# A change to a kernel

A Trainium2 kernel in raw Bass. Each change is traced through the code before it is run; then its result is given, and at the end why.

## The inputs

From the reference program:

~~~python
kernel_name = 'mk_conv_preact_d2_conv_nchw192_665ca9'
~~~

The reference program's inputs, by name, type and shape:

~~~text
x: float32 [16, 192, 32, 32]
L0_conv_ln_w: float32 [192]
L0_conv_ln_b: float32 [192]
L0_conv_w_up: float32 [192, 768]
L0_conv_b_up: float32 [768]
L0_conv_conv_k: float32 [384, 4]
L0_conv_conv_b: float32 [384]
L0_conv_w_q: float32 [384, 384]
L0_conv_w_k: float32 [384, 384]
L0_conv_w_i: float32 [1152, 12]
L0_conv_b_i: float32 [12]
L0_conv_w_f: float32 [1152, 12]
L0_conv_b_f: float32 [12]
L0_conv_skip: float32 [384]
L0_conv_mh_w: float32 [384]
L0_conv_mh_b: float32 [384]
L0_conv_w_down: float32 [384, 192]
L0_conv_b_down: float32 [192]
L0_conv_w_lin: float32 [192, 192]
L0_conv_b_lin: float32 [192]
L0_conv_conv2_w: float32 [192, 192, 3, 3]
L0_conv_conv2_b: float32 [192]
L0_conv_bn_g: float32 [192]
L0_conv_bn_b: float32 [192]
L1_conv_norm1_w: float32 [192]
L1_conv_norm1_b: float32 [192]
L1_conv_in_proj_w: float32 [902, 192]
L1_conv_conv_w: float32 [512, 4]
L1_conv_conv_b: float32 [512]
L1_conv_dt_bias: float32 [6]
L1_conv_A_log: float32 [6]
L1_conv_D_skip: float32 [6]
L1_conv_ssm_norm_w: float32 [384]
L1_conv_out_proj_w: float32 [192, 384]
L1_conv_norm2_w: float32 [192]
L1_conv_norm2_b: float32 [192]
L1_conv_ffn_w1: float32 [384, 192]
L1_conv_ffn_b1: float32 [384]
L1_conv_ffn_w2: float32 [192, 384]
L1_conv_ffn_b2: float32 [192]
~~~

## The kernel

This version passes the check below. Parts that the changes do not touch are left out, as marked.

~~~python
from contextlib import ExitStack
import concourse.bass as bass
from concourse import mybir
F32 = mybir.dt.float32
BF16 = mybir.dt.bfloat16
ALU = mybir.AluOpType
ACT = mybir.ActivationFunctionType
AX = mybir.AxisListType.X
B, C, HW = 16, 192, 32
T = HW * HW
CH = C // 2
INNER = 2 * C
G3 = INNER // 128
NT = T // 512
L = 128
NCH = T // L
# ... lines 17 to 30 left out
CONSTS = {"ident": 128, "causal": 128, "block": 4 * V0, "group": CH, "mean": CH, "expand": 3 * 128,
# ... lines 32 to 34 left out
    at, out = 0, {}
# ... lines 36 to 43 left out
class Signal:
    def __init__(self, sem, per_image, unit=1):
        self.sem, self.per_image, self.unit = sem, per_image, unit
    def at(self, image, count):
        return (image * self.per_image + count) * self.unit
def later(image):
    return not (isinstance(image, int) and image == 0)
class Own:
    def __init__(self, sem):
        self.sem, self.count, self.per_image, self.image, self.before = sem, 0, 0, 0, 0
    def start(self, image):
        if isinstance(image, int) and image == 0:
            self.before = self.count
            self.count = 0
            return
        assert self.per_image in (0, self.count)
        self.per_image = self.count
        self.image, self.count = image, 0
    def step(self):
        self.count += 1
        return 1
    def value(self):
        return self.before + self.image * self.per_image + self.count
def over_images(eng, own, body, after=None, first=2):
# ... lines 68 to 79 left out
def layer0(nc, ctx, d, shared):
    def sb(name, shape, dt=F32):
        return ctx.enter_context(nc.sbuf_tensor(name, shape, dt))
    def signal(name, per_image, unit=1):
        return Signal(ctx.enter_context(nc.semaphore(name)), per_image, unit)
    bank = shared["bank"]
# ... lines 86 to 98 left out
    XG = sb("XG", [CH, 2, T])
# ... lines 100 to 103 left out
    SQ = arena[0:CH, 0:2 * T].rearrange("p (c t) -> p c t", c=2)
    RS = arena[0:CH, 2 * T:3 * T]
# ... lines 106 to 118 left out
    XA = sb("XA", [128, G3, T])
# ... lines 120 to 129 left out
    TI = sb("TI", [128, NH0 * V0])
    TC = sb("TC", [128, NH0 * V0])
    sm = sb("sm", [128, 4, NCH * NH0])
    TZ = sb("TZ", [128, 512])
    YP = sb("YP", [CH, 2, HW + 2, HW + 2])
    YC = sb("YC", [CH, 2, T])
    identb = sb("identb", [128, 128], BF16)
    maskb = sb("maskb", [128, HG, L], BF16)
    a_sel = sb("a_sel", [96, G3, HG * L], BF16)
    b_sel = sb("b_sel", [96, NH0, 128], BF16)
    ident, block, group, mean_w = (cst(n) for n in ("ident", "block", "group", "mean"))
    block_all = block.unsqueeze(1).broadcast_to([128, G3, HG * V0])
    expand = cst("expand")[0:12, :].rearrange("p (g m) -> p g m", g=G3)
    reset = cst("reset")[0:12, :]
    x_loaded = signal("x_loaded", 1, 16)
    gn_stats = signal("gn_stats", 1)
    gn_mean = signal("gn_mean", 1)
    gn_dev = signal("gn_dev", 1)
    gn_var = signal("gn_var", 1)
# ... lines 149 to 157 stand in the diff
    h_ready = signal("h_ready", 4)
    up_mm = signal("up_mm", 16)
    up_evac = signal("up_evac", 16)
    vt_mm = signal("vt_mm", NCH)
    vt_evac = signal("vt_evac", NCH)
    conv_done = signal("conv_done", G3)
    xa_ready = signal("xa_ready", G3)
    qk_mm = signal("qk_mm", 12)
    q_evac = signal("q_evac", 6)
    k_evac = signal("k_evac", 6)
    u_ready = signal("u_ready", G3)
    rx_ready = signal("rx_ready", 1)
    gate_mm = signal("gate_mm", 2)
    gate_evac = signal("gate_evac", 1)
    row_i = signal("row_i", 1)
    row_ab = signal("row_ab", 2)
    row_gx = signal("row_gx", 1)
    part_cast = signal("part_cast", 3)
    part_left = signal("part_left", 2)
# ... lines 177 to 213 left out
    span = lambda n: slice(n * 512, (n + 1) * 512)
# ... lines 215 to 219 left out
    def _(sp):
# ... lines 221 to 233 left out
        for dst, src in loads:
            sp.dma_start(dst, src).then_inc(setup_loaded.sem, 16)
# ... lines 236 to 240 left out
        def body(i):
            if later(i):
                sp.wait_ge(xg_ready.sem, xg_ready.at(i - 1, 2))
# ... lines 244 to 249 left out
    def _(pool):
# ... lines 251 to 260 left out
        def body(i):
# ... lines 262 to 264 left out
            nc.gpsimd.tensor_tensor(X2[:, :, :], X2[:, :, :], XG[:, :, :], ALU.add).then_inc(rx_ready.sem, 1)
# ... lines 266 to 270 left out
            for c in range(NCH):
                for g in range(G3):
# ... lines 273 to 281 left out
                    if j in (5, 8, 11):
                        t = (j - 5) // 3
                        nc.gpsimd.tensor_scalar(XA[:, t, :], XA[:, t, :], w128("skip", t), w128("mh_b", t),
                                                ALU.mult, ALU.add).then_inc(u_ready.sem, 1)
# ... lines 286 to 297 left out
    def _(pe):
        mm = nc.tensor.matmul
        pe.wait_ge(setup_loaded.sem, 13 * 16)
        for c in range(G3):
            for k in range(2 * G3):
                last = mm(bank[0][:, 44 * c:44 * c + 44], WT[:, k, c * 128:(c + 1) * 128], Wg[:, k, :],
# ... lines 304 to 306 left out
        def conv3(i, g, part):
# ... lines 308 to 311 left out
            for k in range(9):
                rhs = YP[:, c, n * 16 + k // 3:n * 16 + k // 3 + 16, k % 3:k % 3 + HW]
                last = mm(bank[g][0:CH, :], Wc3[:, c, k, m * CH:(m + 1) * CH], rhs,
                          start=(c == 0 and k == 0), stop=(c == 1 and k == 8))
            if part == 1:
                last.then_inc(c3_mm.sem, 1)
        def body(i, conv=True, rest=True):
            has_conv = conv and not (isinstance(i, int) and i == 0)
            if has_conv:
                conv3(i - 1, 0, 0)
            if rest:
                pe.wait_ge(gn_stats.sem, gn_stats.at(i, 1))
                if later(i):
                    pe.wait_ge(hT_evac.sem, hT_evac.at(i - 1, 6))
                mm(bank[6][0:CH, 0:4], group[0:CH, :], gs[:, :, 0:2], start=True, stop=True).then_inc(gn_mean.sem, 1)
            if has_conv:
                conv3(i - 1, 0, 1)
            if rest:
                pe.wait_ge(gn_dev.sem, gn_dev.at(i, 1))
                mm(bank[6][0:CH, 8:10], group[0:CH, :], gs[:, :, 2], start=True, stop=True).then_inc(gn_var.sem, 1)
            if has_conv:
# ... lines 333 to 354 stand in the diff
            if has_conv:
                if later(i):
                    pe.wait_ge(c3_evac.sem, c3_evac.at(i - 1, 2))
            if later(i):
                pe.wait_ge(y_done.sem, y_done.at(i - 1, 4))
            pe.wait_ge(h_ready.sem, h_ready.at(i, 4))
            for u in range(16):
                m, n = u // 2, u % 2
                if has_conv and u == 2:
                    pe.wait_ge(c3_evac.sem, c3_evac.at(i - 1, 3))
                if u >= 4:
                    pe.wait_ge(up_evac.sem, up_evac.at(i, u - 3))
                for c in range(2):
                    if m < 6:
                        last = mm(bank[u % 4][:, :], Wup[:, c, m * 128:(m + 1) * 128], H[:, c, span(n)],
                                  start=(c == 0), stop=(c == 1))
                    else:
                        last = mm(bank[u % 4][0:CH, :], Wlin[:, c, (m - 6) * CH:(m - 5) * CH], XG[:, c, span(n)],
                                  start=(c == 0), stop=(c == 1))
                last.then_inc(up_mm.sem, 1)
# ... lines 375 to 385 left out
            for n in range(NT):
                for c in range(2 * G3):
                    w, src = (c, XA[:, c, span(n)]) if c < G3 else (
                        G3 + c, XIN[:, c - G3, PAD + n * 512:PAD + (n + 1) * 512])
                    last = mm(bank[n][0:44, :], Wg[:, w, :], src, start=(c == 0), stop=(c == 2 * G3 - 1))
                last.then_inc(gate_mm.sem, 1)
            for w in range(12):
# ... lines 393 to 399 left out
                for c in range(G3):
                    last = mm(bank[(w + 2) % 4][:, :], W[:, c, m * 128:(m + 1) * 128], XA[:, c, span(n)],
# ... lines 402 to 406 left out
            for k in range(2):
                p = slice(32 * k, 32 * k + NH0)
                for c in range(NCH):
                    last = mm(bank[4 + 2 * k][:, NH0 * c:NH0 * c + NH0], GW[p, chunk(c)], ident[p, p],
                              start=True, stop=True)
                last.then_inc(gw_mm.sem, 1)
            for g in range(G3):
                last = mm(bank[5][:, NCH * g:NCH * g + NCH], expand[:, g, :], GW[0:12, L - 1::L],
# ... lines 415 to 425 left out
            def scores(j):
# ... lines 427 to 434 left out
                mm(bank[j % 2][:, :], K[:, g, chunk(c)], QBD[:, j % 2, :, :], start=True, stop=True)
                e = bank[2 + j % 2]
                mm(e[:, :], identb[:, :], maskb[:, :, :], start=True, stop=False)
                mm(e[:, :], AB3[:, 0, chunk(c)], a_sel[:, g, :], start=False, stop=False)
                for h in range(HG):
                    last = mm(e[:, h * L:(h + 1) * L], b_sel[:, HG * g + h, :], AB3[:, 1, chunk(c)],
                              start=False, stop=(h == HG - 1))
                last.then_inc(se_mm.sem, 1)
            def outputs(j):
# ... lines 444 to 447 left out
                for h in range(HG):
                    o = (HG * g + h) * V0
                    last = mm(bank[6][:, o:o + V0], PB[:, j % 2, h * L:(h + 1) * L], VE[:, c, o:o + V0],
                              start=True, stop=True)
                last.then_inc(o_mm.sem, 1)
            def inter(c):
# ... lines 454 to 456 left out
                for g in range(G3):
                    o = g * HG * V0
                    last = mm(bank[5][:, o:o + HG * V0], Q[:, g, chunk(c)], ST[:, o:o + HG * V0], start=True, stop=True)
                last.then_inc(inter_mm.sem, 1)
            def state(c):
# ... lines 462 to 464 left out
                for g in range(G3):
                    o = g * HG * V0
                    last = mm(bank[4][:, o:o + HG * V0], KT[:, c % 2, 128 * g:128 * g + 128],
# ... lines 468 to 513 left out
            for w in range(4):
# ... lines 515 to 518 left out
                for c in range(G3):
                    last = mm(bank[w][0:CH, :], Wdown[:, c, m * CH:(m + 1) * CH], ZS[:, c, span(n)],
# ... lines 521 to 524 left out
    def _(act):
# ... lines 526 to 537 left out
        def body(i, rest=True):
# ... lines 539 to 543 left out
            for n in range(NT):
                act.wait_ge(d_ready.sem, d_ready.at(i, n + 1))
                A(SQ[:, :, span(n)], H[:, :, span(n)], ACT.Square).then_inc(sq_ready.sem, 1)
                if n == 0 and has_conv:
                    conv_out(i - 1, 0)
            for n in range(NT):
                act.wait_ge(var_mm.sem, var_mm.at(i, n + 1))
                A(RS[:, span(n)], bank[6 + n][0:CH, :], ACT.Ln, bias=eps[0:CH, 0:1]).then_inc(own_a.sem, own_a.step())
            act.wait_ge(own_a.sem, own_a.value())
            for n in range(NT):
                A(RS[:, span(n)], RS[:, span(n)], ACT.Exp, scale=-0.5).then_inc(rs_ready.sem, 1)
            if has_conv:
                conv_out(i - 1, 1)
            for n in range(NT):
# ... lines 558 to 587 left out
            for n in range(NT):
# ... lines 589 to 649 left out
    def _(dve):
        V = nc.vector
# ... lines 652 to 663 left out
        def body(i, rest=True):
# ... lines 665 to 670 left out
            for c in range(2):
                for n in range(NT):
                    V.bn_stats(gst[:, c, 6 * n:6 * n + 6], X[:, c, span(n)]).then_inc(own_v.sem, own_v.step())
            dve.wait_ge(own_v.sem, own_v.value())
            V.memset(gs[:, 0, 3:4], 0.0).then_inc(own_v.sem, own_v.step())
            V.bn_aggr(gs[:, 0, 0:2], gst[:, 0, :]).then_inc(own_v.sem, own_v.step())
            V.bn_aggr(gs[:, 1, 0:2], gst[:, 1, :]).then_inc(gn_stats.sem, 1)
            dve.wait_ge(gn_mean.sem, gn_mean.at(i, 1))
            V.tensor_copy(gs[:, :, 6:8], bank[6][0:CH, 0:4].rearrange("p (c s) -> p c s", c=2)).then_inc(own_v.sem, own_v.step())
            dve.wait_ge(own_v.sem, own_v.value())
            V.tensor_tensor(gs[:, :, 2], gs[:, :, 0], gs[:, :, 6], ALU.subtract).then_inc(own_v.sem, own_v.step())
            dve.wait_ge(own_v.sem, own_v.value())
            V.tensor_tensor(gs[:, :, 2], gs[:, :, 2], gs[:, :, 2], ALU.mult).then_inc(gn_dev.sem, 1)
            dve.wait_ge(gn_var.sem, gn_var.at(i, 1))
            V.scalar_tensor_tensor(gs[:, :, 3], bank[6][0:CH, 8:10], GN_EPS, gs[:, :, 7],
                                   ALU.add, ALU.add).then_inc(gn_sum.sem, 1)
            dve.wait_ge(gn_rstd.sem, gn_rstd.at(i, 1))
            if later(i):
                dve.wait_ge(rx_ready.sem, rx_ready.at(i - 1, 1))
# ... lines 690 to 701 stand in the diff
                dve.wait_ge(rs_ready.sem, rs_ready.at(i, n + 1))
                V.tensor_tensor(H[:, :, span(n)], H[:, :, span(n)],
                                RS[:, span(n)].unsqueeze(1).broadcast_to([CH, 2, 512]), ALU.mult).then_inc(hn_ready.sem, 1)
            if has_conv:
                batch_stats(i - 1, 1)
                batch_stats(i - 1, 2)
            dve.wait_ge(hn_ready.sem, hn_ready.at(i, 2))
            V.memset(XIN[:, :, 0:PAD], 0.0).then_inc(own_v.sem, own_v.step())
            dve.wait_ge(own_v.sem, own_v.value())
            if later(i):
                dve.wait_ge(hT_evac.sem, hT_evac.at(i - 1, 6))
            for g in range(G3):
                dve.wait_ge(up_evac.sem, up_evac.at(i, 2 * g + 2))
                if g == 0:
                    if later(i):
                        dve.wait_ge(ho_ready.sem, ho_ready.at(i - 1, 6))
                V.tensor_scalar(XA[:, g, :], XIN[:, g, 0:T], w128("conv_k", 4 * g), w128("conv_b", g),
                                ALU.mult, ALU.add).then_inc(own_v.sem, own_v.step())
                for t in range(1, TAPS):
                    dve.wait_ge(own_v.sem, own_v.value())
                    ins = V.scalar_tensor_tensor(
                        XA[:, g, :], XIN[:, g, t:t + T], w128("conv_k", 4 * g + t), XA[:, g, :], ALU.mult, ALU.add)
# ... lines 724 to 731 left out
            V.tensor_tensor_scan(R[:, 2, :], reset, R[:, 3, :], 0.0, ALU.mult, ALU.add).then_inc(own_v.sem, own_v.step())
            V.memset(MX[:, 0:1], 0.0).then_inc(own_v.sem, own_v.step())
            V.tensor_tensor_scan(MX[:, 1:1 + T], R[:, 3, :], R[:, 1, :], 0.0, ALU.add, ALU.max).then_inc(own_v.sem, own_v.step())
# ... lines 735 to 740 left out
            V.tensor_tensor(by_chunk(R[:, 0, :]), by_chunk(AB[0:12, 1, :]), spread(MX[:, 0:T:L]), ALU.add).then_inc(own_v.sem, own_v.step())
            V.tensor_tensor(by_chunk(R[:, 3, :]), by_chunk(AB[0:12, 0, :]),
                            spread(AB[0:12, 1, L - 1::L]), ALU.add).then_inc(row_gx.sem, 1)
# ... lines 744 to 761 left out
            def state(c):
# ... lines 763 to 773 left out
                for g in range(G3):
                    o = slice(g * HG * V0, (g + 1) * HG * V0)
                    ins = V.scalar_tensor_tensor(ST[:, o], ST[:, o], DEC[:, g, c:c + 1], TC[:, o], ALU.mult, ALU.add)
# ... lines 777 to 784 left out
            def total(c):
# ... lines 786 to 789 left out
                else:
                    dve.wait_ge(inter_used.sem, inter_used.at(i, c))
                    V.tensor_tensor(out, bank[6][:, 0:NH0 * V0], TI[:, :], ALU.add).then_inc(num_done.sem, 1)
# ... lines 793 to 798 left out
            def center(k):
# ... lines 800 to 807 left out
                V.scalar_tensor_tensor(dd, sm[:, 1, at].unsqueeze(2).broadcast_to([128, n, DH0]),
                                       -1.0 / DH0, num[:, :, 0:DH0], ALU.mult, ALU.add).then_inc(dd_ready.sem, 1)
            def spread_of(k):
# ... lines 811 to 814 left out
                V.scalar_tensor_tensor(sm[:, 2, at], sm[:, 1, at], 1.0 / DH0, sm[:, 0, at],
                                       ALU.mult, ALU.add).then_inc(arg_ready.sem, 1)
# ... lines 817 to 821 left out
            def gate(half, tiles=range(G3)):
                dve.wait_ge(u_ready.sem, u_ready.at(i, 3))
                for g in tiles:
# ... lines 825 to 827 left out
                    V.scalar_tensor_tensor(TZ[:, :], bank[hT_bank[half * G3 + g]][:, :], w128("mh_w", g),
                                           XA[:, g, span(half)], ALU.mult, ALU.add).then_inc(hT_evac.sem, 1)
# ... lines 830 to 869 left out
            for w in range(4):
                n, m = w // 2, w % 2
                dve.wait_ge(down_mm.sem, down_mm.at(i, w + 1))
                V.scalar_tensor_tensor(
                    YP[:, m, 1 + 16 * n:17 + 16 * n, 1:1 + HW], bank[w][0:CH, :].rearrange("p (r s) -> p r s", s=HW),
                    w96("b_down", m), X2[:, m, span(n)].rearrange("p (r s) -> p r s", s=HW), ALU.add, ALU.add).then_inc(y_done.sem, 1)
        over_images(dve, own_v, body, lambda i: body(i, rest=False))
def layer1(nc, ctx, d, shared, out):
    def sb(name, shape, dt=F32):
        return ctx.enter_context(nc.sbuf_tensor(name, shape, dt))
    def signal(name, per_image, unit=1):
        return Signal(ctx.enter_context(nc.semaphore(name)), per_image, unit)
    bank = shared["bank"]
# ... lines 883 to 897 left out
    XG = sb("m_XG", [CH, 2, T])
# ... lines 899 to 901 left out
    XF = sb("XF", [CH, 2, T])
# ... lines 903 to 925 left out
    YT = sb("YT", [128, NCH, INNER])
# ... lines 927 to 931 left out
    OUT = sb("OUT", [CH, 2, T])
# ... lines 933 to 937 left out
    H2, RS2, SQ2 = halves(yt[0:CH, 0:2 * T]), yt[0:CH, 2 * T:3 * T], OUT
    F = GC
    sel = yt[0:96, 0:NH1 * (L + 128)]
    ident, group, mean_w = (cst(n) for n in ("ident", "group", "mean"))
    pick = cst("pick1")[0:64 + NH1, :]
    reset = cst("reset")[0:NH1, :]
    loaded = signal("m_loaded", 0, 16)
    setup = signal("m_setup", 0)
    n_setup = 11
    y_loaded = signal("y_loaded", 1, 16)
    x_loaded = signal("m_x_loaded", 1, 16)
    y_scaled = signal("y_scaled", 2)
    y_leaky = signal("y_leaky", 1)
    x1_ready = signal("x1_ready", 1)
    gn_stats = signal("m_gn_stats", 1)
    gn_mean = signal("m_gn_mean", 1)
    gn_dev = signal("m_gn_dev", 1)
    gn_var = signal("m_gn_var", 1)
    gn_sum = signal("m_gn_sum", 1)
# ... lines 957 to 963 stand in the diff
    hr_ready = signal("hr_ready", 1)
    ht_ready = signal("ht_ready", NCH)
    u_stored = signal("u_stored", 2, 16)
    u_loaded = signal("u_loaded", 1, 16)
    in_mm = signal("in_mm", 18)
    in_evac = signal("in_evac", 18)
    conv_done = signal("m_conv_done", XBC_T)
    xs_ready = signal("xs_ready", 5)
    row_sp = signal("row_sp", 1)
    cu_ready = signal("cu_ready", 1)
    part_cast = signal("m_part_cast", 3)
    part_left = signal("m_part_left", 2)
    row_w = signal("row_w", 1)
    row_we = signal("row_we", 1)
    g_ready = signal("g_ready", 2)
    w_ready = signal("w_ready", 1)
    dg_ready = signal("dg_ready", 1)
    gw_mm = signal("m_gw_mm", 2)
    gt_ready = signal("m_gt_ready", 2)
# ... lines 983 to 1003 left out
    gT_mm = signal("gT_mm", NCH)
    gT_evac = signal("gT_evac", NCH)
    out_mm = signal("out_mm", 4)
    xf_ready = signal("xf_ready", 4)
# ... lines 1008 to 1025 left out
    span = lambda n: slice(n * 512, (n + 1) * 512)
# ... lines 1027 to 1029 left out
    has_back = lambda k: not (isinstance(k, int) and k < 2)
# ... lines 1031 to 1036 left out
    def _(sp):
# ... lines 1038 to 1045 left out
        for dst, src in loads:
            sp.dma_start(dst, src).then_inc(loaded.sem, 16)
# ... lines 1048 to 1051 left out
        def body(k, front=True):
# ... lines 1053 to 1059 left out
            if has_back(k):
# ... lines 1061 to 1073 left out
    def _(pool):
# ... lines 1075 to 1084 left out
        def body(k, front=True):
            i = k - 1
            if has_back(k):
                pool.wait_ge(ln2["var"].sem, ln2["var"].at(k - 2, 2))
                pool.wait_ge(xx_ready.sem, xx_ready.at(k - 2, 4))
                nc.gpsimd.tensor_tensor(OUT[:, :, :], XX[:, :, :], ffn_bias, ALU.add).then_inc(xx_moved.sem, 1)
            if has_main(k):
                if has_back(k):
                    pool.wait_ge(xx_moved.sem, xx_moved.at(k - 2, 1))
                pool.wait_ge(xg_ready.sem, xg_ready.at(i, 2))
                nc.gpsimd.tensor_tensor(XX[:, :, :], X1[:, :, :], XG[:, :, :], ALU.add).then_inc(xs_added.sem, 1)
            if front:
# ... lines 1097 to 1100 left out
                nc.gpsimd.tensor_tensor(X1[:, :, :], Y0[:, :, :], XL, ALU.add).then_inc(x1_ready.sem, 1)
# ... lines 1102 to 1122 left out
                    pool.wait_ge(hv_ready.sem, hv_ready.at(k, 1))
                    rsqrt(hmv[:, :, 3], hmv[:, :, 2]).then_inc(hr_ready.sem, 1)
                pool.wait_ge(xw_ready.sem, xw_ready.at(i, c + 1))
                nc.gpsimd.tensor_tensor(x, x, by_head(w128("D", 0, NH1)), ALU.mult).then_inc(xu_ready.sem, 1)
                if c >= 1:
                    if c == 1:
                        pool.wait_ge(o_used.sem, o_used.at(i, 1))
                    else:
                        pool.wait_ge(y_summed.sem, y_summed.at(i, c - 1))
                    nc.gpsimd.tensor_tensor(YT[:, c - 1, :], YT[:, c - 1, :], ZT[:, c - 1, :], ALU.mult).then_inc(y_gated.sem, 1)
                if c >= 2:
                    reciprocal(c - 2)
            reciprocal(NCH - 2)
            reciprocal(NCH - 1)
        over_images(pool, None, body, lambda k: body(k, False), first=3)
        pool.wait_ge(ln2["var"].sem, ln2["var"].at(B - 1, 2))
        pool.wait_ge(xx_ready.sem, xx_ready.at(B - 1, 4))
        nc.gpsimd.tensor_tensor(OUT[:, :, :], XX[:, :, :], ffn_bias, ALU.add).then_inc(xx_moved.sem, 1)
    @block_ctx.tensor
    def _(pe):
# ... lines 1143 to 1155 stand in the diff
                m, n = w // 2, w % 2
                if taken and w < 4:
                    pe.wait_ge(in_evac.sem, in_evac.at(p + 1, taken - 5 + w))
                if w >= 4:
                    pe.wait_ge(f1_evac.sem, f1_evac.at(p, w - 3))
                for c in range(2):
                    last = mm(bank[(taken + w) % 4][:, :], Wf1[:, c, m * 128:(m + 1) * 128], H2[:, c, span(n)],
                              start=(c == 0), stop=(c == 1))
                last.then_inc(f1_mm.sem, 1)
        def ffn2(p, part, taken):
            pe.wait_ge(f1_evac.sem, f1_evac.at(p, 6))
            for w in (2 * part, 2 * part + 1):
                m, n = w // 2, w % 2
                for c in range(G3):
                    last = mm(bank[(taken + 6 + w) % 4][0:CH, :], Wf2[:, c, m * CH:(m + 1) * CH], F[:, c, span(n)],
                              start=(c == 0), stop=(c == 2))
                last.then_inc(f2_mm.sem, 1)
        def group_mean(k):
            pe.wait_ge(gn_stats.sem, gn_stats.at(k, 1))
            if has_main(k):
                pe.wait_ge(in_evac.sem, in_evac.at(k - 1, 18))
            mm(bank[5][0:CH, 0:4], group[0:CH, :], gs[:, :, 0:2], start=True, stop=True).then_inc(gn_mean.sem, 1)
        def group_spread(k):
            pe.wait_ge(gn_dev.sem, gn_dev.at(k, 1))
            mm(bank[5][0:CH, 8:10], group[0:CH, :], gs[:, :, 2], start=True, stop=True).then_inc(gn_var.sem, 1)
        def by_token(k, q):
            pe.wait_ge(xg_ready.sem, xg_ready.at(k, 2))
# ... lines 1183 to 1186 left out
            for j in range(4):
                c, half = 2 * q + j // 2, j % 2
                last = nc.tensor.transpose(bank[7][:, CH * j:CH * j + CH], XG[:, half, chunk(c)], ident[0:CH, 0:CH])
            last.then_inc(ht_mm.sem, 1)
        def body(k, front=True):
# ... lines 1192 to 1198 left out
            def project(first, last_one):
                for pos in range(first, last_one):
                    w = in_order[pos]
                    if pos in (10, 11):
                        if has_back(k):
                            pe.wait_ge(ln2["d"].sem, ln2["d"].at(p, 2))
                    elif pos >= 12:
                        pe.wait_ge(in_evac.sem, in_evac.at(i, pos - 5))
                    elif pos >= 4:
                        pe.wait_ge(in_evac.sem, in_evac.at(i, pos - 3))
                    elif later(i):
                        pe.wait_ge(xx_ready.sem, xx_ready.at(p, pos + 1))
                    b = bank[in_bank[pos]]
                    for c in range(2):
                        flags = dict(start=(c == 0), stop=(c == 1))
                        if w < 10:
                            r = tile_rows(w)
                            last = mm(b[0:r.stop - r.start, :], Win[:, c, r], U[:, c, span(w % 2)], **flags)
                        else:
                            last = mm(b[:, 0:INNER], U[:, c, chunk(w - 10)], Win[:, c, 0:INNER], **flags)
                    last.then_inc(in_mm.sem, 1)
# ... lines 1220 to 1229 stand in the diff
                ffn2(p, 0, 18)
            if front:
                group_mean(k)
            if has_back(k):
                ffn2(p, 1, 18)
            if front:
                group_spread(k)
            if has_back(k):
                pe.wait_ge(ln2["rs"].sem, ln2["rs"].at(p, 2))
            pe.wait_ge(g_ready.sem, g_ready.at(i, 2))
            pe.wait_ge(w_ready.sem, w_ready.at(i, 1))
            for c in range(NCH):
                last = mm(bank[6][:, 18 * c:18 * c + 18], GWD[:, chunk(c)], pick, start=True, stop=True)
            last.then_inc(gw_mm.sem, 1)
            pe.wait_ge(dg_ready.sem, dg_ready.at(i, 1))
            mm(bank[6][0:NS, 256:256 + NCH * NH1], ones[:, :], DG[:, :, :], start=True, stop=True).then_inc(gw_mm.sem, 1)
            def tokens(c):
                pe.wait_ge(xs_ready.sem, xs_ready.at(i, 5))
                if c:
# ... lines 1249 to 1256 left out
            def scores(c):
                if c == 0:
                    pe.wait_ge(in_evac.sem, in_evac.at(i, 18))
                    pe.wait_ge(part_cast.sem, part_cast.at(i, 3))
                    if has_back(k):
# ... lines 1262 to 1264 left out
                mm(bank[c % 2][:, 0:L], BS[:, chunk(c)], CS[:, chunk(c)], start=True, stop=True).then_inc(s_mm.sem, 1)
                for r in range(2):
# ... lines 1267 to 1269 left out
                    mm(e, identb[:, :], maskb[:, :, :], start=True, stop=False)
                    mm(e, CU3[:, chunk(c)], a_sel[:, r, :], start=False, stop=False)
                    for h in range(HB):
                        last = mm(bank[2 + r][:, h * L:(h + 1) * L], b_sel[:, HB * r + h, :], CU3[:, chunk(c)],
                                  start=False, stop=(h == HB - 1))
                    last.then_inc(e_mm.sem, 1)
            def state(c):
# ... lines 1277 to 1281 left out
                mm(bank[6][0:NS, 0:INNER], XT[:, c, INNER:KX], XW[:, c % 2, :], start=True, stop=True).then_inc(state_mm.sem, 1)
            def outputs(c):
# ... lines 1284 to 1286 left out
                for h in range(NH1):
                    if h % HB == 0:
                        pe.wait_ge(p_ready.sem, p_ready.at(i, 2 * c + 1 + h // HB))
                    last = mm(bank[4][:, DH1 * h:DH1 * h + DH1],
# ... lines 1291 to 1293 left out
            def inter(c):
# ... lines 1295 to 1297 left out
                mm(bank[5][:, 0:INNER], CS[:, chunk(c)], ST[:, :], start=True, stop=True).then_inc(inter_mm.sem, 1)
            def by_channel(c):
# ... lines 1300 to 1308 left out
                last.then_inc(gT_mm.sem, 1)
            def output(n):
# ... lines 1311 to 1314 left out
                for m in range(2):
                    for c in range(G3):
                        last = mm(bank[2 * n + m][0:CH, :], Wout[:, c, m * CH:(m + 1) * CH], GC[:, c, span(n)],
# ... lines 1318 to 1321 left out
            tokens(1)
            for c in range(NCH):
                if c + 1 < NCH:
                    scores(c + 1)
                if c == 1 and front:
                    pe.wait_ge(gn_sum.sem, gn_sum.at(k, 1))
                if c >= 1:
                    inter(c)
                if c < NCH - 1:
                    state(c)
                if c + 2 < NCH:
                    tokens(c + 2)
                outputs(c)
                if c < 4 and front:
                    by_token(k, c)
                if c >= 3:
                    by_channel(c - 3)
            by_channel(5)
            output(0)
            by_channel(6)
# ... lines 1342 to 1349 stand in the diff
            ffn2(p, 1, 0)
        over_images(pe, None, body, lambda k: body(k, False), first=3)
        last_back(B - 1)
    @block_ctx.scalar
    def _(act):
        A = nc.scalar.activation
        A(R[:, 0, 0:1], rows("A_log")[0:NH1, :], ACT.Exp).then_inc(setup.sem, 1)
        act.wait_ge(setup.sem, n_setup)
        def squares(i, src, dst):
            for n in range(NT):
                act.wait_ge(ln2["d"].sem, ln2["d"].at(i, n + 1))
                if n == 0:
                    if later(i):
                        act.wait_ge(stored.sem, stored.at(i - 1, 1))
                A(dst[:, :, span(n)], src[:, :, span(n)], ACT.Square).then_inc(ln2["sq"].sem, 1)
        def deviations(i, dst):
            for n in range(NT):
                act.wait_ge(ln2["var"].sem, ln2["var"].at(i, n + 1))
                A(dst[:, span(n)], bank[6 + n][0:CH, :], ACT.Ln, bias=eps[0:CH, 0:1]).then_inc(ln2["ln"].sem, 1)
            for n in range(NT):
                act.wait_ge(ln2["ln"].sem, ln2["ln"].at(i, n + 1))
                A(dst[:, span(n)], dst[:, span(n)], ACT.Exp, scale=-0.5).then_inc(ln2["rs"].sem, 1)
        def affine(i, buf, w, b):
            for n in range(NT):
                act.wait_ge(ln2["hn"].sem, ln2["hn"].at(i, n + 1))
                for c in range(2):
                    A(buf[:, c, span(n)], buf[:, c, span(n)], ACT.Identity,
                        bias=w96(b, c), scale=w96(w, c)).then_inc(ln2["h"].sem, 1)
# ... lines 1378 to 1386 left out
        def body(k, front=True):
# ... lines 1388 to 1420 left out
            if has_back(k):
                squares(p, H2, SQ2)
# ... lines 1423 to 1432 left out
            if has_back(k):
                deviations(p, RS2)
# ... lines 1435 to 1437 left out
            if has_back(k):
# ... lines 1439 to 1447 left out
            if has_back(k):
# ... lines 1449 to 1451 left out
            act.wait_ge(xg_ready.sem, xg_ready.at(i, 2))
            for c in range(2):
                A(XF[:, c, :], XG[:, c, :], ACT.Copy).then_inc(xf_copied.sem, 1)
# ... lines 1455 to 1475 left out
            def channels(c):
                act.wait_ge(gT_mm.sem, gT_mm.at(i, c + 1))
# ... lines 1478 to 1495 left out
        def last_back(p):
            squares(p, H2, SQ2)
            deviations(p, RS2)
# ... lines 1499 to 1503 left out
    def _(dve):
        V = nc.vector
# ... lines 1506 to 1509 left out
        V.tensor_scalar(bns[:, :, 2], bns[:, :, 1], GN_EPS, None, ALU.add).then_inc(own_v.sem, own_v.step())
        dve.wait_ge(own_v.sem, own_v.value())
        for g in range(G3):
            ins = V.tensor_scalar(Wout[:, g, :], Wout[:, g, :], w128("ssm_w", g), None, ALU.mult)
            ins.then_inc(*((own_v.sem, own_v.step()) if g else (setup.sem, 1)))
        V.tensor_copy(identb[:, :], ident).then_inc(setup.sem, 1)
        V.tensor_copy(maskb[:, :, :], cst("causal").unsqueeze(1).broadcast_to([128, HB, L])).then_inc(setup.sem, 1)
        V.tensor_copy(a_sel[:, :, :], sel[:, 0:NH1 * L].rearrange("p (g n) -> p g n", g=2)).then_inc(setup.sem, 1)
        dve.wait_ge(setup.sem, n_setup - 2)
        dve.wait_ge(setup.sem, n_setup - 1)
        V.tensor_copy(b_sel[:, :, :], sel[:, NH1 * L:].rearrange("p (g n) -> p g n", g=NH1)).then_inc(own_v.sem, own_v.step())
        V.tensor_scalar(rows("A_log")[0:NH1, :], R[:, 0, 0:1], -1.0, None, ALU.mult).then_inc(own_v.sem, own_v.step())
        V.tensor_tensor(bns[:, :, 4], bns[:, :, 3], shared["w96_pair"]("bn_g"), ALU.mult).then_inc(own_v.sem, own_v.step())
        dve.wait_ge(own_v.sem, own_v.value())
        V.tensor_tensor(bns[:, :, 3], bns[:, :, 0], bns[:, :, 4], ALU.mult).then_inc(own_v.sem, own_v.step())
        dve.wait_ge(own_v.sem, own_v.value())
        V.tensor_tensor(bns[:, :, 5], shared["w96_pair"]("bn_b"), bns[:, :, 3], ALU.subtract).then_inc(setup.sem, 1)
        dve.wait_ge(setup.sem, n_setup)
        def deviate(i, src, dst):
            for n in range(NT):
                dve.wait_ge(ln2["mean"].sem, ln2["mean"].at(i, n + 1))
# ... lines 1531 to 1536 stand in the diff
                V.tensor_tensor(buf[:, :, span(n)], buf[:, :, span(n)],
                                  rs[:, span(n)].unsqueeze(1).broadcast_to([CH, 2, 512]), ALU.mult).then_inc(ln2["hn"].sem, 1)
        def group_stats(k):
            dve.wait_ge(x1_ready.sem, x1_ready.at(k, 1))
            for c in range(2):
                for n in range(NT):
                    V.bn_stats(gst[:, c, 6 * n:6 * n + 6], X1[:, c, span(n)]).then_inc(own_f.sem, own_f.step())
            dve.wait_ge(own_f.sem, own_f.value())
            V.memset(gs[:, 0, 3:4], 0.0).then_inc(own_f.sem, own_f.step())
            V.bn_aggr(gs[:, 0, 0:2], gst[:, 0, :]).then_inc(own_f.sem, own_f.step())
            V.bn_aggr(gs[:, 1, 0:2], gst[:, 1, :]).then_inc(gn_stats.sem, 1)
        def group_deviation(k):
            dve.wait_ge(gn_mean.sem, gn_mean.at(k, 1))
            V.tensor_copy(gs[:, :, 6:8], bank[5][0:CH, 0:4].rearrange("p (c s) -> p c s", c=2)).then_inc(own_f.sem, own_f.step())
            dve.wait_ge(own_f.sem, own_f.value())
            V.tensor_tensor(gs[:, :, 2], gs[:, :, 0], gs[:, :, 6], ALU.subtract).then_inc(own_f.sem, own_f.step())
            dve.wait_ge(own_f.sem, own_f.value())
            V.tensor_tensor(gs[:, :, 2], gs[:, :, 2], gs[:, :, 2], ALU.mult).then_inc(gn_dev.sem, 1)
        def group_variance(k):
            dve.wait_ge(gn_var.sem, gn_var.at(k, 1))
            V.scalar_tensor_tensor(gs[:, :, 3], bank[5][0:CH, 8:10], GN_EPS, gs[:, :, 7],
                                   ALU.add, ALU.add).then_inc(gn_sum.sem, 1)
        def group_norm(k):
# ... lines 1560 to 1563 left out
            for c in range(2):
                V.tensor_scalar(XG[:, c, :], X1[:, c, :], gs[:, c, 6:7], gs[:, c, 5:6],
                                ALU.subtract, ALU.mult).then_inc(xg_ready.sem, 1)
# ... lines 1567 to 1575 left out
        def token_center(k, q):
# ... lines 1577 to 1580 left out
            if q == 3:
                V.tensor_scalar(hmv[:, :, 2], hmv[:, :, 1], GN_EPS, None, ALU.add).then_inc(hv_ready.sem, 1)
        def token_norm(k, g):
            dve.wait_ge(own_f.sem, own_f.value())
            dve.wait_ge(hr_ready.sem, hr_ready.at(k, 1))
            for c in range(4 * g, 4 * g + 4):
                V.scalar_tensor_tensor(ht(c), ht(c), hmv[:, c, 3:4], n1[:, 1, :],
                                       ALU.mult, ALU.add).then_inc(ht_ready.sem, 1)
        def finish(p, taken):
            dve.wait_ge(xx_moved.sem, xx_moved.at(p, 1))
            for w in range(4):
                m, n = w // 2, w % 2
                dve.wait_ge(f2_mm.sem, f2_mm.at(p, w + 1))
                V.tensor_tensor(OUT[:, m, span(n)], bank[(taken + 6 + w) % 4][0:CH, :], OUT[:, m, span(n)], ALU.add).then_inc(out_ready.sem, 1)
        def body(k, front=True):
# ... lines 1596 to 1615 left out
            if has_back(k):
                deviate(p, XF, H2)
            def convolve(g):
                at = (3, 0, 1, 2).index(g)
                dve.wait_ge(in_evac.sem, in_evac.at(i, 2 * at + 4))
                if at == 0:
                    if later(i):
                        dve.wait_ge(xt_mm.sem, xt_mm.at(i - 1, NCH))
                V.tensor_scalar(CV[:, g, :], XBC[:, g, 0:T], w128("m_conv_w", 4 * g), w128("m_conv_b", g),
                                ALU.mult, ALU.add).then_inc(own_v.sem, own_v.step())
                for t in range(1, TAPS):
                    dve.wait_ge(own_v.sem, own_v.value())
                    ins = V.scalar_tensor_tensor(
                        CV[:, g, :], XBC[:, g, t:t + T], w128("m_conv_w", 4 * g + t), CV[:, g, :], ALU.mult, ALU.add)
                    if t == TAPS - 1:
                        ins.then_inc(conv_done.sem, 1)
                    else:
                        ins.then_inc(own_v.sem, own_v.step())
            def split(part):
                a, b = slice(32 * part, 32 * part + NH1), slice(32 * part + 32, 32 * part + 32 + NH1)
# ... lines 1636 to 1641 stand in the diff
            V.tensor_scalar(R[:, 1, :], R[:, 0, :], rows("A_log")[0:NH1, :], None, ALU.mult).then_inc(own_v.sem, own_v.step())
            dve.wait_ge(own_v.sem, own_v.value())
            V.tensor_tensor_scan(CU[0:NH1, :], reset, R[:, 1, :], 0.0, ALU.mult, ALU.add).then_inc(cu_ready.sem, 1)
            dve.wait_ge(cu_ready.sem, cu_ready.at(i, 1))
            by_chunk = lambda ap: ap.rearrange("p (c l) -> p c l", l=L)
            V.scalar_tensor_tensor(by_chunk(R[:, 1, :]), by_chunk(CU[0:NH1, :]), -1.0,
                                   CU[0:NH1, L - 1::L].unsqueeze(2).broadcast_to([NH1, NCH, L]),
                                   ALU.mult, ALU.add).then_inc(row_w.sem, 1)
            convolve(0)
            split(0)
            if has_back(k):
                scale(p, H2, RS2)
            split(1)
            convolve(1)
            convolve(2)
            if front:
                group_stats(k)
                group_deviation(k)
            dve.wait_ge(g_ready.sem, g_ready.at(i, 2))
            V.tensor_tensor(DG[:, :, :], GWD[0:NH1, L - 1::L].unsqueeze(2).broadcast_to([NH1, NCH, NH1]),
# ... lines 1662 to 1664 left out
            if has_back(k):
# ... lines 1666 to 1680 left out
            def state(c):
# ... lines 1682 to 1692 left out
                V.tensor_tensor(ST[:, :], ST[:, :], bank[6][0:NS, 0:INNER], ALU.add).then_inc(st_ready.sem, 1)
# ... lines 1694 to 1698 left out
            def total(c):
                dve.wait_ge(o_mm.sem, o_mm.at(i, c + 1))
                if c == 0:
                    dve.wait_ge(xu_ready.sem, xu_ready.at(i, 1))
                    V.tensor_tensor(YT[:, c, :], bank[4][:, 0:INNER], XT[:, c, 0:INNER], ALU.add).then_inc(o_used.sem, 1)
                    return
                dve.wait_ge(inter_used.sem, inter_used.at(i, c))
                V.tensor_tensor(YT[:, c, :], bank[4][:, 0:INNER], TI[:, :], ALU.add).then_inc(o_used.sem, 1)
                dve.wait_ge(o_used.sem, o_used.at(i, c + 1))
                dve.wait_ge(xu_ready.sem, xu_ready.at(i, c + 1))
                if c < NCH - 1:
                    V.tensor_tensor(YT[:, c, :], YT[:, c, :], XT[:, c, 0:INNER], ALU.add).then_inc(y_summed.sem, 1)
                    return
                V.tensor_tensor(YT[:, c, :], YT[:, c, :], XT[:, c, 0:INNER], ALU.add).then_inc(own_v.sem, own_v.step())
                dve.wait_ge(own_v.sem, own_v.value())
                V.tensor_tensor(YT[:, c, :], YT[:, c, :], ZT[:, c, :], ALU.mult).then_inc(y_gated.sem, 1)
            def mean_square(c):
                dve.wait_ge(ss_ready.sem, ss_ready.at(i, c + 1))
                V.tensor_scalar(SS[:, c:c + 1], SS[:, c:c + 1], 1.0 / INNER, 1e-5, ALU.mult, ALU.add).then_inc(ms_ready.sem, 1)
# ... lines 1718 to 1735 left out
                    if 2 <= c <= 5:
                        token_moments(k, c - 2)
                    if 3 <= c <= 5:
                        token_center(k, c - 3)
                    if c == 5:
                        token_center(k, 3)
                total(c)
                if c >= 1:
                    mean_square(c - 1)
                if front and c == 7:
                    token_norm(k, 0)
                    token_norm(k, 1)
            mean_square(NCH - 1)
            normalise(NCH - 2)
            normalise(NCH - 1)
            dve.wait_ge(xf_copied.sem, xf_copied.at(i, 2))
            dve.wait_ge(xs_added.sem, xs_added.at(i, 1))
            for w in range(4):
                n, m = w // 2, w % 2
# ... lines 1755 to 1762 stand in the diff
        last_back(B - 1)
def program(nc, d, out):
    with ExitStack() as ctx:
        def sb(name, shape, dt=F32):
            return ctx.enter_context(nc.sbuf_tensor(name, shape, dt))
        bank = [ctx.enter_context(nc.psum_tensor(f"bank{n}", [128, 512], F32)) for n in range(8)]
        w96, w128, rows, consts = (sb("col96", [CH, W96]), sb("col128", [128, W128]), sb("rows_sb", [12, 4]),
                                   sb("consts_sb", [128, WC]))
        shared = {
            "bank": bank, "consts": consts, "eps": sb("eps", [128, 2]), "bn": sb("bn", [CH, 2, B * 12]),
            "w96_sb": w96, "w128_sb": w128, "rows_sb": rows, "n_setup0": 21,
            "setup_done": Signal(ctx.enter_context(nc.semaphore("setup_done")), 0),
            "w96": lambda n, c: w96[:, AT96[n][0] + c:AT96[n][0] + c + 1],
            "w96_pair": lambda n: w96[:, AT96[n][0]:AT96[n][1]],
            "w128": lambda n, c, k=1: w128[:, AT128[n][0] + c:AT128[n][0] + c + k],
            "rows": lambda n: rows[:, ROWS.index(n):ROWS.index(n) + 1],
            "cst": lambda n: consts[:, ATC[n][0]:ATC[n][1]],
        }
        d["yc"] = nc.dram_tensor("yc", (B, CH, 2 * T), F32, kind=d.get("yc_kind", "Internal")).ap()
        d["u"] = nc.dram_tensor("u", (B, C * T), F32, kind="Internal").ap()
# ... lines 1783 to 1787 left out
def constants():
# ... lines 1789 to 1799 left out
    c["mean"][:CH] = 1.0 / C
# ... lines 1801 to 1845 left out
def kernel(**inputs):
# ... lines 1847 to 1852 left out
    for name, a in laid_out(inputs).items():
        a = _np.ascontiguousarray(a)
        arrays[f"in_{name}"] = a
        d[name] = nc.dram_tensor(f"in_{name}", a.shape, _mybir.dt.from_np(a.dtype), kind="ExternalInput").ap()
    out = nc.dram_tensor("out_0", inputs["x"].shape, _mybir.dt.float32, kind="ExternalOutput").ap()
# ... lines 1858 to 1860 left out
~~~

## The check

Each version is built for the chip and then run in the instruction-level simulator with its race detector on. The run must end, and the outputs must be finite and agree with the reference within bounds. A version can fail by a data race, a semaphore race, a deadlock, NaN or inf, wrong values, a read of memory that it has not written, or a refusal by the build. The simulator fills memory that was never written with NaN and refuses most reads of bytes that still belong to an earlier tile. The race detector takes semaphore waits and drains, with what follows from them, as order. Queue order serves between TensorE's matmuls and transposes, except in the row-tile case below; on another engine it does not order a compute instruction's write after an earlier compute instruction's read, whatever the distance. It also counts as data races, when nothing orders them, two engines on one PSUM bank and 32-partition quadrant, reads included; two matmuls from different row tiles of one tiling mode into one bank and quadrant; and two Pool instructions in which different Q7 cores both read or both write the same 16 partitions, the cores being counted from each operand's start partition. A wait on an engine's compute instruction covers its earlier compute instructions. Most reads of SBUF or PSUM bytes last written under another tensor's name are refused, padding included.

## Change 1, to the kernel above

~~~diff
--- before.py
+++ after.py
@@ -149,9 +149,11 @@
     gn_sum = signal("gn_sum", 1)
     gn_rstd = signal("gn_rstd", 1)
     xg_ready = signal("xg_ready", 2)
+    xsum_ready = signal("xsum_ready", 2)
     mean_mm = signal("mean_mm", 2)
     d_ready = signal("d_ready", 2)
     sq_ready = signal("sq_ready", 2)
+    sqsum_ready = signal("sqsum_ready", 2)
     var_mm = signal("var_mm", 2)
     rs_ready = signal("rs_ready", 2)
     hn_ready = signal("hn_ready", 2)
@@ -333,22 +335,18 @@
                 conv3(i - 1, 1, 0)
             if rest:
                 for n in range(NT):
-                    pe.wait_ge(xg_ready.sem, xg_ready.at(i, 2))
-                    for c in range(2):
-                        last = mm(bank[4 + n][0:CH, :], mean_w[0:CH, :], XG[:, c, span(n)], start=(c == 0), stop=(c == 1))
-                    last.then_inc(mean_mm.sem, 1)
+                    pe.wait_ge(xsum_ready.sem, xsum_ready.at(i, n + 1))
+                    mm(bank[4 + n][0:CH, :], mean_w[0:CH, :], RS[:, span(n)], start=True, stop=True).then_inc(mean_mm.sem, 1)
             if has_conv:
                 conv3(i - 1, 1, 1)
             if not rest:
                 conv3(i - 1, 2, 0), conv3(i - 1, 2, 1), conv3(i - 1, 3, 0), conv3(i - 1, 3, 1)
                 return
             for n in range(NT):
-                pe.wait_ge(sq_ready.sem, sq_ready.at(i, n + 1))
+                pe.wait_ge(sqsum_ready.sem, sqsum_ready.at(i, n + 1))
                 if n == 0:
                     pe.wait_ge(gn_rstd.sem, gn_rstd.at(i, 1))
-                for c in range(2):
-                    last = mm(bank[6 + n][0:CH, :], mean_w[0:CH, :], SQ[:, c, span(n)], start=(c == 0), stop=(c == 1))
-                last.then_inc(var_mm.sem, 1)
+                mm(bank[6 + n][0:CH, :], mean_w[0:CH, :], SQ[:, 0, span(n)], start=True, stop=True).then_inc(var_mm.sem, 1)
             if has_conv:
                 conv3(i - 1, 2, 0)
                 conv3(i - 1, 2, 1)
@@ -690,12 +688,18 @@
             for c in range(2):
                 V.tensor_scalar(XG[:, c, :], X[:, c, :], gs[:, c, 6:7], gs[:, c, 5:6],
                                 ALU.subtract, ALU.mult).then_inc(xg_ready.sem, 1)
+            dve.wait_ge(xg_ready.sem, xg_ready.at(i, 2))
+            for n in range(NT):
+                V.tensor_tensor(RS[:, span(n)], XG[:, 0, span(n)], XG[:, 1, span(n)], ALU.add).then_inc(xsum_ready.sem, 1)
             if later(i):
                 dve.wait_ge(up_mm.sem, up_mm.at(i - 1, 12))
             for n in range(NT):
                 dve.wait_ge(mean_mm.sem, mean_mm.at(i, n + 1))
                 V.tensor_tensor(H[:, :, span(n)], XG[:, :, span(n)],
                                 bank[4 + n][0:CH, :].unsqueeze(1).broadcast_to([CH, 2, 512]), ALU.subtract).then_inc(d_ready.sem, 1)
+            for n in range(NT):
+                dve.wait_ge(sq_ready.sem, sq_ready.at(i, n + 1))
+                V.tensor_tensor(SQ[:, 0, span(n)], SQ[:, 0, span(n)], SQ[:, 1, span(n)], ALU.add).then_inc(sqsum_ready.sem, 1)
             if has_conv:
                 batch_stats(i - 1, 0)
             for n in range(NT):
@@ -957,7 +961,7 @@
     gn_rstd = signal("m_gn_rstd", 1)
     xg_ready = signal("m_xg_ready", 2)
     ln2 = {n: signal(f"ln2_{n}", c) for n, c in
-           [("mean", 2), ("d", 2), ("sq", 2), ("var", 2), ("ln", 2), ("rs", 2), ("hn", 2), ("h", 4)]}
+           [("sum", 2), ("mean", 2), ("d", 2), ("sq", 2), ("sqsum", 2), ("var", 2), ("ln", 2), ("rs", 2), ("hn", 2), ("h", 4)]}
     ht_mm = signal("ht_mm", 4)
     ht_evac = signal("ht_evac", 4)
     hv_ready = signal("hv_ready", 1)
@@ -1143,13 +1147,11 @@
         mm = nc.tensor.matmul
         pe.wait_ge(loaded.sem, 6 * 16)
         pe.wait_ge(setup.sem, n_setup)
-        def average(i, kind, src, ready, count):
+        def average(p, kind, src, ready):
             b = 4 if kind == "mean" else 6
             for n in range(NT):
-                pe.wait_ge(ready.sem, ready.at(i, count if kind == "mean" else n + 1))
-                for c in range(2):
-                    last = mm(bank[b + n][0:CH, :], mean_w[0:CH, :], src[:, c, span(n)], start=(c == 0), stop=(c == 1))
-                last.then_inc(ln2[kind].sem, 1)
+                pe.wait_ge(ready.sem, ready.at(p, n + 1))
+                mm(bank[b + n][0:CH, :], mean_w[0:CH, :], src[:, span(n)], start=True, stop=True).then_inc(ln2[kind].sem, 1)
         def ffn1(p, taken):
             pe.wait_ge(ln2["h"].sem, ln2["h"].at(p, 4))
             for w in range(6):
@@ -1220,10 +1222,10 @@
             pe.wait_ge(u_loaded.sem, u_loaded.at(i, 1))
             project(0, 4)
             if has_back(k):
-                average(p, "mean", XF, xf_ready, 4)
+                average(p, "mean", RS2, ln2["sum"])
             project(4, 10)
             if has_back(k):
-                average(p, "var", SQ2, ln2["sq"], 0)
+                average(p, "var", SQ2[:, 0, :], ln2["sqsum"])
             project(10, 18)
             if has_back(k):
                 ffn1(p, 18)
@@ -1342,8 +1344,8 @@
             by_channel(7)
             output(1)
         def last_back(p):
-            average(p, "mean", XF, xf_ready, 4)
-            average(p, "var", SQ2, ln2["sq"], 0)
+            average(p, "mean", RS2, ln2["sum"])
+            average(p, "var", SQ2[:, 0, :], ln2["sqsum"])
             pe.wait_ge(xx_ready.sem, xx_ready.at(p, 4))
             ffn1(p, 0)
             ffn2(p, 0, 0)
@@ -1531,6 +1533,10 @@
                 V.tensor_tensor(dst[:, :, span(n)], src[:, :, span(n)],
                                   bank[4 + n][0:CH, :].unsqueeze(1).broadcast_to([CH, 2, 512]),
                                   ALU.subtract).then_inc(ln2["d"].sem, 1)
+        def sum_squares(p):
+            for n in range(NT):
+                dve.wait_ge(ln2["sq"].sem, ln2["sq"].at(p, n + 1))
+                V.tensor_tensor(SQ2[:, 0, span(n)], SQ2[:, 0, span(n)], SQ2[:, 1, span(n)], ALU.add).then_inc(ln2["sqsum"].sem, 1)
         def scale(i, buf, rs):
             for n in range(NT):
                 dve.wait_ge(ln2["rs"].sem, ln2["rs"].at(i, n + 1))
@@ -1636,6 +1642,8 @@
                 dve.wait_ge(part_cast.sem, part_cast.at(i, part + 1))
                 V.tensor_tensor(CU[b, :], CU[a, :], CU3[a, :], ALU.subtract).then_inc(part_left.sem, 1)
             convolve(3)
+            if has_back(k):
+                sum_squares(p)
             dve.wait_ge(row_sp.sem, row_sp.at(i, 1))
             V.scalar_tensor_tensor(R[:, 0, :], R[:, 0, :], 0.0, R[:, 1, :], ALU.max, ALU.add).then_inc(own_v.sem, own_v.step())
             dve.wait_ge(own_v.sem, own_v.value())
@@ -1755,8 +1763,12 @@
                 dve.wait_ge(out_mm.sem, out_mm.at(i, w + 1))
                 V.tensor_tensor(XF[:, m, span(n)], bank[w][0:CH, :], XF[:, m, span(n)], ALU.add).then_inc(xf_ready.sem, 1)
                 V.tensor_tensor(XX[:, m, span(n)], bank[w][0:CH, :], XX[:, m, span(n)], ALU.add).then_inc(xx_ready.sem, 1)
+                if m == 1:
+                    dve.wait_ge(xf_ready.sem, xf_ready.at(i, w + 1))
+                    V.tensor_tensor(RS2[:, span(n)], XF[:, 0, span(n)], XF[:, 1, span(n)], ALU.add).then_inc(ln2["sum"].sem, 1)
         def last_back(p):
             deviate(p, XF, H2)
+            sum_squares(p)
             scale(p, H2, RS2)
             finish(p, 0)
         over_images(dve, None, body, lambda k: body(k, False), first=3)
~~~

### Trace

1. Hunks, in order.
   - Layer 0 signals: adds `xsum_ready` and `sqsum_ready`, 2 per image each.
   - Layer 0 PE: mean matmuls into banks 4 and 5 read `RS[:, span(n)]` after `xsum_ready`. Variance matmuls into banks 6 and 7 read `SQ[:, 0, span(n)]` after `sqsum_ready`. Each is one matmul with start and stop.
   - Layer 0 DVE: a wait on `xg_ready` 2, two adds into `RS`, and two in-place adds into `SQ[:, 0]`.
   - Layer 1 signals: `ln2` gains `sum` and `sqsum`, 2 each.
   - Layer 1 PE: `average` takes a single plane and one matmul per half; its two callers in `body` pass `RS2` and `SQ2[:, 0, :]`.
   - `last_back` on PE: same two calls.
   - Layer 1 DVE: new `sum_squares`; called after `convolve(3)`; the final loop writes `RS2[:, span(n)]` when `m == 1`; `last_back` calls `sum_squares`.

2. Layer 0 mean, data. `XG` is written by two `tensor_scalar` instructions, and `dve.wait_ge(xg_ready.sem, xg_ready.at(i, 2))` stands before the adds, so the reads are ordered. At image 0 the value is 2; at image 5 it is 12. PE waits 1 and then 2 on `xsum_ready` for image 0. K is 96, N is 512, and the output is one 2 KiB bank, which is legal.

3. Does the early write of `RS` overtake an earlier use of that arena slice? DVE ends image i-1 with a wait on `down_mm.at(i - 1, 4)`, which covers all PE work up to that matmul. Its own earlier reads are covered in image i by `gn_mean`, which PE raises after `gn_stats`, a later DVE instruction. Other views of the arena are defined in left-out lines (106 to 118), so nothing further is asserted about their uses by other engines.

4. Within the image, ACT overwrites `RS` with Ln after `var_mm.at(i, n + 1)`. Those matmuls follow both mean matmuls on PE, and the Trainium skill's TensorE text says matmuls complete in program order. Thus the mean reads of `RS` are finished before the Ln writes.

5. Layer 0 squares. ACT's Square n raises `sq_ready`; DVE waits n+1, adds in place over identical addresses, and raises `sqsum_ready`. The removed PE waits were `xg_ready` 2 and `sq_ready` n+1, and both follow through the new signals; the `gn_rstd` wait remains. Is there a cycle? ACT runs `conv_out(i - 1, 0)` between the two squares; PE issued `conv3(i - 1, 0, 1)` before the mean matmuls, so that evacuation does not need `sqsum_ready`. The printed lines show no cycle.

6. Layer 1 squares. `SQ2` is `OUT`. ACT squares after `ln2["d"]`, and DVE has issued `deviate` before `convolve(3)`, so the wait in `sum_squares` can be met. PE waits on `sqsum` after `project(4, 10)`. `convolve(3)` has at = 0 and waits `in_evac` 4, from projections 0 to 3; these precede the variance matmuls. No cycle here either. Pool writes `OUT` with `ffn_bias` only after `ln2["var"]` 2, which covers PE's reads of plane 0, and DVE's reads of plane 1 precede `sqsum`.

7. Layer 1 sum, data and counts. `xf_ready` is raised once per w. At w = 1 the wait is 2 and at w = 3 it is 4, so both planes of half n are present. The new signal gets one increment per half, 2 per image, matching `("sum", 2)`.

8. Layer 1 sum, destination. `RS2` is `yt[0:CH, 2 * T:3 * T]`, and H2, RS2 together span 3T = 3072 columns. `YT` is `[128, NCH, INNER]` with NCH = 8 and INNER = 384, also 3072 columns. The definition of `yt` is left out, but its name and extent fit a flat view of `YT`. Chunk 5 is columns 1920 to 2303, chunk 6 is 2304 to 2687, chunk 7 is 2688 to 3071. `RS2[:, span(0)]` is columns 2048 to 2559: the tail of chunk 5 and the first 256 columns of chunk 6, on partitions 0 to 95.

9. Is `YT` chunk 6 dead when DVE writes there? The PE tail is `by_channel(5)`, `output(0)`, `by_channel(6)`, `by_channel(7)`, `output(1)`. With `n, m = w // 2, w % 2` and banks `2 * n + m`, out_mm counts 1 and 2 come from `output(0)`. At w = 1 DVE has waited only for `out_mm.at(i, 2)`, plus `xf_copied`, `xs_added` and `xf_ready`. None of these covers `by_channel(6)`, which PE issues after `output(0)`. The body of `by_channel` is left out; it raises `gT_mm` and feeds the channel layout `GC` from the tokens that `total` puts in `YT`, so a read of `YT[:, 6, :]` is the natural reading.

10. Could a previous wait protect it? Formerly the first writes to that region were H2 and RS2 in the following iteration, after `xf_ready` 4 and hence after `output(1)`, behind all `by_channel` calls. The moved first write loses that protection. At w = 3, `out_mm.at(i, 4)` follows `by_channel(7)`, so the second half, columns 2560 to 3071, is safe; only span(0) is exposed.

11. If `normalise` instead wrote elsewhere, its own DVE read of `YT` chunk 6 would still lack a visible wait before the w = 1 write: `output(0)` stands after `by_channel(5)` only. Queue order on DVE does not order a write after an earlier read under the check. Either reading leaves chunk 6 unordered.

12. PSUM: `average` still uses banks 4 to 7 at the same places in the PE order, and the wait on `sum` 1 or 2 is after `xf_ready` 2 or 4 of the same image. The weaker first wait opens bank 4 no earlier than iteration k reaches it after `project(0, 4)`.

13. Forecast: the layer 0 part and `sum_squares` appear ordered. The finding is the write to `RS2[:, span(0)]` after `out_mm` 2, while PE may still transpose `YT` chunk 6. The race detector should report it in the first main iteration of layer 1, before any comparison of values. The residual doubt is the left-out body of `by_channel` and the definition of `yt`.

Verdict before the run: it fails with a data race (chance of passing: 8 in 100).

### Result

The version failed with a data race.

~~~text
RaceCondition: Single-core race (core 0)
WRITE(YT) without proper synchronization with prior op READ(YT) which is PE instruction #9330, but this WRITE is only synchronized with PE instructions through #9329.
Prior Instruction I-6272 :  PE Matmult wait:S[gT_evac]>=6 out=[dt.float32@bank7_set:[[512, 128], [1, 128]]] in=[dt.float32@consts_sb_set:[[2006, 128], [1, 128]], dt.float32@YT_set+2304:[[3072, 128], [1, 128]]] start_tensor_calc=True stop_tensor_calc=True is_transpose=True tile_size=(128, 128) tile_position=(0, 0) 
Current Instruction I-9316 : DVE TensorTensor wait:S[xf_ready]>=2 out=[dt.float32@YT_set+2048:[[3072, 96], [1, 512]]] in=[dt.float32@XF_set:[[2048, 96], [1, 512]], dt.float32@XF_set+1024:[[2048, 96], [1, 512]]] op=AluOpType.add  update:S[ln2_sum]++1
~~~

## Trying a fix

Step 9 found this fault: PE instruction #9330, the transpose reading `YT_set+2304` (chunk 6) behind `gT_evac` 6, is uncovered when DVE I-9316 writes 512 columns from `YT_set+2048` after `xf_ready` 2. A repair must place that write behind `out_mm` 4.

~~~diff
--- before.py
+++ after.py
@@ -1764,7 +1764,7 @@
                 V.tensor_tensor(XF[:, m, span(n)], bank[w][0:CH, :], XF[:, m, span(n)], ALU.add).then_inc(xf_ready.sem, 1)
                 V.tensor_tensor(XX[:, m, span(n)], bank[w][0:CH, :], XX[:, m, span(n)], ALU.add).then_inc(xx_ready.sem, 1)
-                if m == 1:
-                    dve.wait_ge(xf_ready.sem, xf_ready.at(i, w + 1))
-                    V.tensor_tensor(RS2[:, span(n)], XF[:, 0, span(n)], XF[:, 1, span(n)], ALU.add).then_inc(ln2["sum"].sem, 1)
+            dve.wait_ge(xf_ready.sem, xf_ready.at(i, 4))
+            for n in range(NT):
+                V.tensor_tensor(RS2[:, span(n)], XF[:, 0, span(n)], XF[:, 1, span(n)], ALU.add).then_inc(ln2["sum"].sem, 1)
         def last_back(p):
             deviate(p, XF, H2)
~~~

Both adds now follow the wait on `out_mm` 4, which PE raises after `by_channel(7)`, so every transpose of `YT` is covered. The `sum` count stays at 2 per image, and `xf_ready` 4 covers all four planes read. What remains open is hidden: a left-out use of the `yt` area before the mean matmuls, or a left-out ACT wait ahead of `squares` that closes a cycle with `sum_squares`. Both look unlikely. Chance of passing: 83 in 100.

The patched version passed the check.

The run confirms that moving both adds behind the loop cures the fault; the patched version was not run on a chip. The first add gives up its place between w = 1 and w = 2. "A repair must place that write behind `out_mm` 4" is too strong: waiting for `gT_mm` 7 would cover `by_channel(6)`. "All four planes" are two planes in two halves. The forecast's doubts about left-out lines did not show as faults.

## Why change 1 failed

The rule, from the message, is that a write needs synchronization past a prior read by another engine. In the passing kernel `deviations` made the next write to `RS2`'s columns. It followed a mean matmul that waited for all of `xf_ready`, hence for `output(1)`.

The Trainium skill's architecture overview calls unsynchronized access by two engines a real hazard. On a chip the sum could replace gated tokens before their transpose. How often was not run.

The trace in hindsight. The forecast was right, and steps 8 and 9 decided it.

Step 11 is false: "its own DVE read of `YT` chunk 6 would still lack a visible wait". `dve.wait_ge(xf_ready.sem, xf_ready.at(i, w + 1))` stands directly before the add. `xf_ready` is raised by a DVE compute instruction after `normalise(NCH - 2)`, and a wait on an engine's compute instruction covers its earlier compute instructions. So "Either reading leaves chunk 6 unordered" fails too: only the PE read is open. Step 10 is wrong to count `H2` among the former first writes to that region: `H2` is built on `yt[0:CH, 0:2 * T]`, columns 0 to 2047, so only the `RS2` write reached it.

Steps 8 and 9 inferred the left-out `yt` and `by_channel`; the message settles both. Step 3 left the arena's other users open; the patched version's pass found no fault there.

To carry over. When a change writes an aliased scratch region earlier than before, map its columns onto the old tensor and find the other engine's last reader. Check that the wait before the new write covers that reader, not merely an instruction issued just ahead of it.
